# A change to a kernel

A Trainium2 kernel in raw Bass for eight cores. Each change is traced through the code before it is run; then its result is given, and at the end why.

## The inputs

From the reference program:

~~~python
kernel_name = 'mk_sandwich_d1_jaxref_1024_98165c'
def setup_inputs(seed: int = 0):
    np.random.seed(seed)
    _w = jnp.asarray
    def _L0_attn_setup():
        import jax, jax.numpy as jnp
        import numpy as np
        DIM = 1024
        STATE_DIM = 256
        SEL_HIDDEN = 512
        BATCH = 4
        SEQ = 4096
        key = jax.random.key(seed)
        ks = jax.random.split(key, 6)
        x = jax.random.normal(ks[0], (BATCH, SEQ, DIM), dtype=jnp.float32)
        W_in = jax.random.normal(ks[1], (STATE_DIM, DIM), dtype=jnp.float32) / np.sqrt(DIM)
        W_sel_in = jax.random.normal(ks[2], (SEL_HIDDEN, DIM), dtype=jnp.float32) / np.sqrt(DIM)
        W_sel_out = jax.random.normal(ks[3], (4 * STATE_DIM, SEL_HIDDEN), dtype=jnp.float32) / np.sqrt(SEL_HIDDEN)
        W_out = jax.random.normal(ks[4], (DIM, STATE_DIM), dtype=jnp.float32) / np.sqrt(STATE_DIM)
        d_param = jnp.ones((STATE_DIM,), dtype=jnp.float32)
        return {'x': x, 'W_in': W_in, 'W_sel_in': W_sel_in, 'W_sel_out': W_sel_out, 'W_out': W_out, 'd_param': d_param}
    _L0_attn_in = _L0_attn_setup()
    def _L0_ffn_setup():
        import jax, jax.numpy as jnp
        import numpy as np
        B, S, D_MODEL, D_HIDDEN = (4, 2048, 1024, 4096)
        def act_quant(x):
            scale = 127.0 / jnp.clip(jnp.max(jnp.abs(x), axis=-1, keepdims=True), 1e-05)
            return jnp.clip(jnp.round(x * scale), -128, 127) / scale
        def weight_quant(w):
            scale = 1.0 / jnp.clip(jnp.mean(jnp.abs(w)), 1e-05)
            return jnp.clip(jnp.round(w * scale), -1, 1) / scale
        def bit_linear(x, w):
            xq = x + jax.lax.stop_gradient(act_quant(x) - x)
            wq = w + jax.lax.stop_gradient(weight_quant(w) - w)
            return jnp.einsum('bsd,hd->bsh', xq, wq)
        def depthwise_conv1d(x_bcl, w, b):
            y = jax.lax.conv_general_dilated(x_bcl, w, window_strides=(1,), padding=[(1, 1)], dimension_numbers=('NCH', 'OIH', 'NCH'), feature_group_count=x_bcl.shape[1])
            return y + b[None, :, None]
        key = jax.random.key(seed)
        ks = jax.random.split(key, 5)
        lim1 = 1.0 / np.sqrt(D_MODEL)
        lim2 = 1.0 / np.sqrt(D_HIDDEN)
        limc = 1.0 / np.sqrt(3.0)
        return {'x': jax.random.normal(ks[0], (B, S, D_MODEL), dtype=jnp.float32), 'w1': jax.random.uniform(ks[1], (D_HIDDEN, D_MODEL), jnp.float32, -lim1, lim1), 'conv_w': jax.random.uniform(ks[2], (D_HIDDEN, 1, 3), jnp.float32, -limc, limc), 'conv_b': jax.random.uniform(ks[3], (D_HIDDEN,), jnp.float32, -limc, limc), 'w2': jax.random.uniform(ks[4], (D_MODEL, D_HIDDEN), jnp.float32, -lim2, lim2)}
    _L0_ffn_in = _L0_ffn_setup()
    _d = {
        "L0_attn_x": _L0_attn_in["x"],
        "L0_attn_W_in": _L0_attn_in["W_in"],
        "L0_attn_W_sel_in": _L0_attn_in["W_sel_in"],
        "L0_attn_W_sel_out": _L0_attn_in["W_sel_out"],
        "L0_attn_W_out": _L0_attn_in["W_out"],
        "L0_attn_d_param": _L0_attn_in["d_param"],
        "L0_ffn_w1": _L0_ffn_in["w1"],
        "L0_ffn_conv_w": _L0_ffn_in["conv_w"],
        "L0_ffn_conv_b": _L0_ffn_in["conv_b"],
        "L0_ffn_w2": _L0_ffn_in["w2"],
    }
    _x0 = _d["L0_attn_x"]
    _d["L0_attn_x"] = jax.random.normal(jax.random.fold_in(jax.random.key(seed), 1), (8, 4096, 1024), dtype=_x0.dtype)
    del _x0
    return _d
~~~

## The kernel

This version passes the check below. Parts that the changes do not touch are left out, as marked.

~~~python
import numpy as np
import concourse.bass as bass
import concourse.mybir as mybir
from contextlib import ExitStack
from concourse.bass_utils import run_bass_kernel_spmd
from concourse.alu_op_type import AluOpType as OP
F32 = mybir.dt.float32
BF16 = mybir.dt.bfloat16
F8 = mybir.dt.float8e4
I16 = mybir.dt.int16
AF = mybir.ActivationFunctionType
AX = mybir.AxisListType.X
D = 1024
T_TOK = 4096
HD = 4096
NST = 256
SEL = 512
EPS = 1e-5
RC = 12582912.0
NG = 32
NB = 16
NF = 8
NXS = 10
NH4 = 72
LAG = 6
NW = 32 * NF
KEPT1 = (11, 12, 13, 14, 15)
KEPT2 = {1: 5, 2: 6, 0: 4}
_R1 = [(1, p) for p in KEPT1 + tuple(range(11))]
_S2 = [(2, p) for p in list(range(3, 16)) + list(KEPT2)]
ORDER = ([(0, p) for p in range(16)] + _R1[:2] + [t_ for i in range(14) for t_ in (_R1[2 + i], _S2[i])]
         + _S2[14:] + [(3, p) for p in range(16)])
NK = len(ORDER)
LAST_SUM = (15, max(k for k in range(NK) if ORDER[k][0] == 2))
N_SUM = [sum(h in (0, 2) for h, _ in ORDER[:k + 1]) for k in range(NK)]
N_RND = [sum(h in (1, 3) for h, _ in ORDER[:k + 1]) for k in range(NK)]
N_H = NG + 7
N_SLOT = NW + 32 + LAG + 8
FIRST = 35
SEQ = [("H", H) for H in range(FIRST)]
_n = 0
for _H in range(FIRST, N_H):
    SEQ += [("n", _n), ("n", _n + 1), ("n", _n + 2), ("H", _H)]
    _n += 3
SEQ += [("n", n) for n in range(_n, N_SLOT)]
def places():
    at, k = {}, 0
    for kind, i in SEQ:
        if kind == "H" and i >= FIRST:
            on = ""
        elif kind == "H":
            on = "c" if i < 1 else "a" if i == 8 or i > 24 else "ac"
        else:
            on = "a" if i % 4 == 2 else ""
        for pos in on:
            if k <= NK:
                at[(kind, i, pos)] = k
                k += 1
    return at
PLACES = places()
WHEN = {PLACES[(kind, i, pos)]: min(i, FIRST) if kind == "H" else FIRST + i / 3
        for kind, i, pos in PLACES}
def buffers():
    kept, last, out = {}, [-1] * 7, []
    for k, (h, p) in enumerate(ORDER):
        free = None
        if h % 2 and (h, p) in kept:
            b = kept.pop((h, p))
        else:
            if h == 2 and p in KEPT2:
                may = [KEPT2[p]]
            elif h == 3:
                may = [5, 6] + [4] * (p < 7) + [3] * (p < 10)
            else:
                may = (0, 1, 2, 3) if (h, p) in ((1, 9), (1, 10)) else range(7)
            b = min((i for i in may if i not in kept.values()), key=lambda i: last[i])
            free = last[b]
        if (h == 0 and p in KEPT1) or (h == 2 and p in KEPT2):
            kept[(h + 1, p)] = b
        last[b] = k
        out.append((b, free))
    return out
BUFS = buffers()
N_LOAD = [sum(b == BUFS[k][0] and free is not None for b, free in BUFS[:k + 1]) for k in range(NK)]
def build_program():
    nc = bass.Bass("TRN2", target_bir_lowering=False)
    x_h = nc.dram_tensor("x", [T_TOK, D], F32, kind="ExternalInput").ap()
    winT_h = nc.dram_tensor("winT", [128, 8 * NST], F32, kind="ExternalInput").ap()
    wselT_h = nc.dram_tensor("wselT", [128, 8 * SEL], F32, kind="ExternalInput").ap()
    wsoT_h = nc.dram_tensor("wsoT", [128, 4 * D], F32, kind="ExternalInput").ap()
    woutT_h = nc.dram_tensor("woutT", [128, 2 * D], F32, kind="ExternalInput").ap()
    w1T_h = nc.dram_tensor("w1T", [128, 8 * HD], F32, kind="ExternalInput").ap()
    w2T_h = nc.dram_tensor("w2T", [128, 32 * D], F32, kind="ExternalInput").ap()
    dp_h = nc.dram_tensor("dp", [128, 2], F32, kind="ExternalInput").ap()
    cw_h = nc.dram_tensor("cw", [128, 96], F32, kind="ExternalInput").ap()
    cb_h = nc.dram_tensor("cb", [128, 32], F32, kind="ExternalInput").ap()
    out_h = nc.dram_tensor("out", [T_TOK, D], F32, kind="ExternalOutput").ap()
    place = [(nc.sbuf_base + 31) // 32 * 32]
    size = {F32: 4, BF16: 2, F8: 1}
    def sb(name, cols, dt):
        at = place[0]
        place[0] = at + (cols * size[dt] + 31) // 32 * 32
        return nc.alloc_sbuf_tensor_at(name, [128, cols], dt, offset=at)
    w1q = sb("w1q", 8 * HD, F8)
    w2q_at = place[0]
    w2q = sb("w2q", 32 * D, F8)
    identf = sb("identf", 128, F32)
    identb = sb("identb", 128, BF16)
    ones = sb("ones", 128, F32)
    dp2 = sb("dp2", 2, F32)
    cwt = sb("cwt", 96, F32)
    cbt = sb("cbt", 32, F32)
# ... lines 113 to 117 left out
    xqT0 = sb("xqT0", 4096, BF16)
    x2q = [sb("x2q%d" % k, D, F32) for k in range(2)]
    xqm = sb("xqm", D, BF16)
    both_end = place[0]
    winT = sb("winT_b", 8 * NST, BF16)
    wselT = sb("wselT_b", 8 * SEL, BF16)
    wsoT = sb("wsoT_b", 4 * D, BF16)
    xinT = [sb("xinT%d" % k, 8 * 256, BF16) for k in range(2)]
    assert place[0] == both_end + 28 * 1024
    woutT = sb("woutT_b", 2 * D, BF16)
    xn = [sb("xn%d" % k, D, BF16) for k in range(2)]
# ... lines 129 to 135 left out
    junk8 = sb("junk8", D, F8)
    assert place[0] <= both_end + 56 * 1024
    place[0] = both_end + 56 * 1024
    stg56 = [sb("stg%d" % k, 2 * D, F32) for k in (5, 6)]
    assert place[0] == both_end + NH4 * 1024
    stg4 = sb("stg4", 2 * D, F32)
    xs_at = place[0]
    xs = [sb("xs%d" % k, D, F32) for k in range(NXS)]
    a_end = place[0]
    place[0] = w2q_at
    stg = [sb("stg%d" % k, 2 * D, F32) for k in range(4)] + [stg4] + stg56
    assert place[0] <= w2q_at + 32 * D
    place[0] = both_end
    h4 = sb("h4", NH4 * 512, BF16)
    xqT = [xqT0, sb("xqT1", 4096, BF16)]
    place[0] = xs_at + 2 * 4 * D
    hp = sb("hp", 8 * 514, BF16)
    bt = [sb("bt%d" % k, 1024, BF16) for k in range(2)]
    acc = sb("acc", 1024, BF16)
# ... lines 155 to 159 left out
    hxq = sb("hxq", 32, BF16)
    assert place[0] <= xs_at + 7 * 4 * D
    place[0] = xs_at + 7 * 4 * D
    yev = [sb("yev%d" % k, D, F32) for k in range(2)]
    assert a_end <= nc.sbuf_usable_end, (a_end, nc.sbuf_usable_end)
    sm_at = {}
    def cols(name, n):
        if name not in sm_at:
            sm_at[name] = (sum(w for _, w in sm_at.values()), n)
        at, w = sm_at[name]
        assert w == n and at + w <= 256
        return sm[:, at:at + n]
    st_ = ExitStack()
    with st_:
        sem = lambda name: st_.enter_context(nc.semaphore(name))
        ps = lambda name, n: st_.enter_context(nc.psum_tensor(name, [128, n], F32))
        d_w = [sem("d_w%d" % k) for k in range(5)]
        d_small = [sem("d_small%d" % k) for k in range(3)]
        d_x = [sem("d_x%d" % k) for k in range(NXS)]
        d_x2 = [sem("d_x2_%d" % k) for k in range(NXS)]
        d_stg = [sem("d_stg%d" % k) for k in range(7)]
        d_xq = [sem("d_xq%d" % k) for k in range(2)]
        d_out = [sem("d_out%d" % k) for k in range(2)]
        g_set = sem("g_set")
        v_set = sem("v_set")
        v_wo = sem("v_wo")
        a_wo = sem("a_wo")
        a_abs = sem("a_abs")
        v_rnd = sem("v_rnd")
        a_sgn = sem("a_sgn")
        v_wsum = sem("v_wsum")
        p_wsum = sem("p_wsum")
        v_mean = sem("v_mean")
        v_raw1 = sem("v_raw1")
        v_st1 = sem("v_st1")
        g_e1 = sem("g_e1")
        g_r1 = sem("g_r1")
# ... lines 197 to 277 left out
        def steps(H):
            gT, go = (in_range(H - d, NG) for d in (1, 6))
            bu_ = in_range((H - 3) // 2, NB) if H % 2 == 1 else None
            bg = in_range((H - 4) // 2, NB) if H % 2 == 0 else None
            br = in_range((H - 5) // 2, NB) if H % 2 == 1 else None
            return gT, go, bu_, bg, br
        def quant(H, d):
            i = H - d - 12
            return i // 4 if i % 4 == 0 and 0 <= i // 4 < 4 else None
        def stage(k):
            b = BUFS[k][0]
            return stg[b], d_stg[b], 16 * N_LOAD[k]
        W_ = 2 * D
        ring = lambda n: n % NH4
        pair = lambda n: h4[:, 512 * ring(n - 1):512 * ring(n - 1) + 1024]
        def piece(q):
            f, g, j = q // 16, (q % 16) // 4, q % 4
            c = ring(32 * f + 8 * j)
            return h43[:, c:c + 8, 128 * g:128 * (g + 1)]
        def rows(G):
            if G == 0:
                return 1, 128, 0
            if G == NG:
                return 0, 1, T_TOK - 1
            return 0, 128, 128 * G - 1
        n_mean = {}
        for (kind, H, pos), k in PLACES.items():
            if k in LAST_SUM:
                n_mean[H + 1] = ORDER[k][0] // 2
        with nc.Block() as block:
            @block.sync
            def _(sy):
                def load_x(g):
                    if g >= NG:
                        return
                    old = g - NXS
                    if old >= 0:
                        sy.wait_ge(d_x2[old % NXS], 16 * (old // NXS + 1))
                    sy.dma_start(out=slot(g)[:, :], in_=x_h[128 * g:128 * (g + 1), :]).then_inc(
                        d_x[g % NXS], 16)
                loads = [k for k in range(NK) if BUFS[k][1] is not None]
                def stage_weights(now):
                    while loads and WHEN[loads[0]] <= now + 3 and (
                            BUFS[loads[0]][1] < 0 or WHEN[BUFS[loads[0]][1]] <= now - 2):
                        k = loads.pop(0)
                        (h, p), free = ORDER[k], BUFS[k][1]
                        S_, s, _ = stage(k)
                        if free >= 0 and ORDER[free][0] in (0, 2):
                            sy.wait_ge(a_abs, N_SUM[free])
                        elif free >= 0:
                            sy.wait_ge(a_sgn, N_RND[free])
                        src = w1T_h if h < 2 else w2T_h
                        sy.dma_start(out=S_[:, :], in_=src[:, W_ * p:W_ * (p + 1)]).then_inc(s, 16)
                def load_x2q(g):
                    if g < NG:
                        if g >= 2:
                            sy.wait_ge(v_xq, g - 1)
                        sy.wait_ge(d_x2[g % NXS], 16 * (g // NXS + 1))
                        sy.dma_start(out=x2q[g % 2][:, :], in_=out_h[128 * g:128 * (g + 1), :]).then_inc(
                            d_xq[g % 2], 16)
                def half(H):
                    if 2 <= H < NG:
                        sy.wait_ge(v_st1, H - 1)
                    g = in_range(H - 7, NG)
                    if g is not None:
                        sy.wait_ge(v_x2, g + 1)
                        sy.dma_start(out=out_h[128 * g:128 * (g + 1), :], in_=slot(g)[:, :]).then_inc(
                            d_x2[g % NXS], 16)
                    load_x(H + 2)
                    gl = quant(H, -2)
                    if gl is not None:
                        load_x2q(gl)
                    if H == 34:
                        load_x2q(4)
                        load_x2q(5)
                    stage_weights(H)
                def ffn(n):
                    gq, r = 4 + n // 8, n % 8
                    if gq < NG and r == 5:
                        load_x2q(gq + 2)
                    stage_weights(FIRST + n / 3)
                sy.dma_start(out=dp2[:, :], in_=dp_h[:, :]).then_inc(d_small[0], 16)
                load_x(0)
                load_x(1)
                sy.dma_start(out=x2q[0][:, :], in_=woutT_h[:, 0:D]).then_inc(d_w[3], 16)
                sy.dma_start(out=x2q[1][:, :], in_=woutT_h[:, D:2 * D]).then_inc(d_w[4], 16)
                sy.dma_start(out=cwt[:, :], in_=cw_h[:, :]).then_inc(d_small[1], 16)
                sy.dma_start(out=cbt[:, :], in_=cb_h[:, :]).then_inc(d_small[2], 16)
                for kind, i in SEQ:
                    if kind == "H":
                        half(i)
                    else:
                        ffn(i)
                for k in range(2):
                    sy.wait_ge(d_out[k], 16 * len(range(k, NG + 1, 2)))
            @block.vector
            def _(v):
                v.wait_ge(g_set, 1)
                v.tensor_copy(identb[:, :], identf[:, :]).then_inc(v_set, 1)
                v.wait_ge(d_small[0], 16)
                v.tensor_scalar_mul(dp2[:, :], dp2[:, :], 0.5).then_inc(v_set, 1)
                def wout_means():
                    for n in range(2):
                        c = cols("wom%d" % n, 1)
                        v.wait_ge(d_w[3 + n], 16)
                        v.reduce_sum(c, x2q[n][:, :], AX).then_inc(v_wo, 1)
                        v.wait_ge(v_wo, 2 * n + 1)
                        v.tensor_scalar(c, c, -1.0 / D, None, OP.mult).then_inc(v_wo, 1)
                def ln1_stats(g):
                    X, both = slot(g), cols("bn1_%d" % (g % 2), 12)
                    v.wait_ge(d_x[g % NXS], 16 * (g // NXS + 1))
                    if g >= 2:
                        v.wait_ge(v_st1, g - 1)
                    v.bn_stats(both[:, 0:6], X[:, 0:512])
                    v.bn_stats(both[:, 6:12], X[:, 512:1024]).then_inc(v_raw1, 1)
                    v.wait_ge(v_raw1, g + 1)
                    v.bn_aggr(mv1[:, 2 * g:2 * g + 2], both).then_inc(v_st1, 1)
                def ln1_Tev(g):
                    b, s = g // 2, g % 2
                    dst = xinT[b % 2].ap().rearrange("p (k t) -> p k t", k=8)[:, :, 128 * s:128 * (s + 1)]
                    if b >= 2:
                        v.wait_ge(p_sel, b - 1)
                    v.wait_ge(p_t1, g + 1)
                    v.tensor_copy(dst, pT0b[:, :, :]).then_inc(v_t1, 1)
# ... lines 402 to 439 left out
                def out_res(g):
                    X = slot(g)
                    v.wait_ge(g_r2, g + 1)
                    v.wait_ge(a_xn, g + 1)
                    v.scalar_tensor_tensor(X[:, :], pO[:, :], cols("r2_%d" % (g % 2), 1), X[:, :],
                                           OP.mult, OP.add).then_inc(v_x2, 1)
                def ln3_center(g):
                    X = x2q[g % 2]
                    v.wait_ge(d_xq[g % 2], 16 * (g // 2 + 1))
                    v.tensor_scalar(X[:, :], X[:, :], mv1[:, 2 * g:2 * g + 1], None,
                                    OP.subtract).then_inc(v_cen, 1)
                def ln3_max(g):
                    v.wait_ge(v_cen, g + 1)
                    v.tensor_reduce(cols("mx%d" % (g % 2), 1), x2q[g % 2][:, :], AX, OP.max,
                                    apply_absolute_value=True).then_inc(v_mx, 1)
# ... lines 455 to 465 left out
                def quant_x(g):
                    if g:
                        v.wait_ge(p_t2, g)
                    v.wait_ge(a_k, g + 1)
                    v.tensor_scalar(xqm[:, :], x2q[g % 2][:, :], -RC, cols("g1%d" % (g % 2), 1),
                                    OP.add, OP.mult).then_inc(v_xq, 1)
                def weight_step(k):
                    if k < NK and k in LAST_SUM:
                        i = ORDER[k][0] // 2
                        v.wait_ge(a_abs, 16 * (i + 1))
                        v.reduce_sum(wsum[:, 64 * i + 32:64 * i + 33], wsum[:, 64 * i:64 * i + 16],
                                     AX).then_inc(v_wsum, 1)
                def weight_round(k):
                    if k >= NK or ORDER[k][0] in (0, 2):
                        return
                    h, p = ORDER[k]
                    S_, s, landed = stage(k)
                    v.wait_ge(s, landed)
                    v.wait_ge(v_mean, 2 if h == 1 else 5)
                    if BUFS[k][1] is None:
                        v.wait_ge(a_abs, N_SUM[ORDER.index((h - 1, p))])
                    v.tensor_scalar(S_[:, :], S_[:, :], wcons[:, h:h + 1], RC,
                                    OP.mult, OP.add).then_inc(v_rnd, 1)
                def mean_end(i):
# ... lines 490 to 494 left out
                    if i == 0:
                        v.wait_ge(d_small[1], 16)
                        v.wait_ge(v_mean, 2)
                        v.tensor_scalar(cwt[:, :], cwt[:, :], wcons[:, 0:1], None, OP.mult).then_inc(v_mean, 1)
                def half(H):
                    gT, go, bu_, bg, br = steps(H)
                    gs, gf, gk = quant(H, 0), quant(H, 1), quant(H, 2)
                    if H in n_mean:
                        mean_end(n_mean[H])
                    if H < NG:
                        ln1_stats(H)
                    if gT is not None:
                        ln1_Tev(gT)
                    if H == 2:
                        wout_means()
                    if ("H", H, "a") in PLACES:
                        weight_round(PLACES[("H", H, "a")])
                    if go is not None and go % 2 == 0:
                        out_stats(go)
                    if gk is not None:
                        quant_x(gk)
                    if gs is not None:
                        ln3_center(gs)
                        ln3_max(gs)
                    if gf is not None:
                        ln3_fin(gf)
                    if br is not None:
                        recur(br)
                    if go is not None:
                        out_res(go)
                    if br is not None:
                        gate(br)
                    for pos in "ac":
                        if ("H", H, pos) in PLACES:
                            weight_step(PLACES[("H", H, pos)])
                    if ("H", H, "c") in PLACES:
                        weight_round(PLACES[("H", H, "c")])
                def conv0(n):
# ... lines 533 to 535 left out
                    if n == 0:
                        v.wait_ge(p_ad, NB)
                        v.wait_ge(d_small[2], 16)
                    if n == 28:
                        v.wait_ge(p_o, NG)
# ... lines 541 to 543 left out
                    v.tensor_scalar(h43[:, ring(n), :], hp3[:, n % 8, 0:512], cwt[:, 3 * c:3 * c + 1],
                                    cbt[:, c:c + 1], OP.mult, OP.add).then_inc(v_ts, 1)
                def conv2(n):
                    c, H_ = n % 32, h43[:, ring(n), :]
                    v.wait_ge(v_ts, n + 1)
                    v.scalar_tensor_tensor(H_, hp3[:, n % 8, 2:514], cwt[:, 3 * c + 2:3 * c + 3], H_,
                                           OP.mult, OP.add).then_inc(v_stt, 1)
                def conv1(n):
                    i = n // 2
                    v.wait_ge(v_stt, n + 1)
                    v.wait_ge(a_bt, n + 1)
                    v.tensor_tensor(pair(n), pair(n), bt[i % 2][:, :], OP.add).then_inc(v_cv, 1)
# ... lines 556 to 568 left out
                def absmax_halves(f):
                    v.wait_ge(v_mxp, 16 * (f + 1))
                    if f:
                        v.wait_ge(p_am, f)
                    v.tensor_tensor(amax[:, :], acc[:, 0:512], acc[:, 512:1024], OP.max).then_inc(v_amax, 1)
                def scales(f):
                    mab, inv, s2, g2 = [cols("%s_%d" % (n, f % 2), 4) for n in ("mab2", "inv2", "sc2", "g2")]
                    v.wait_ge(p_am, f + 1)
                    v.tensor_reduce(mab, pT0b[:, 0:4, :], AX, OP.max).then_inc(v_s1, 1)
                    v.wait_ge(v_s1, f + 1)
                    v.tensor_scalar(mab, mab, 1e-5, None, OP.max).then_inc(v_s2, 1)
                    v.wait_ge(v_s2, f + 1)
                    v.reciprocal(inv, mab).then_inc(v_s3, 1)
                    v.tensor_scalar(g2, mab, wcons[:, 2:3], 1.0 / 127.0, OP.mult, OP.mult)
                    v.wait_ge(v_s3, f + 1)
                    v.tensor_scalar(s2, inv, 127.0, None, OP.mult).then_inc(v_sc, 1)
                def bcast(f):
                    if f >= 2:
                        v.wait_ge(v_q, 16 * (f - 1))
                    v.wait_ge(p_bc2, f + 1)
                    v.tensor_copy(bc2[f % 2][:, :], pT1[:, :]).then_inc(v_bc2, 1)
# ... lines 590 to 596 left out
                def quant_rnd(q):
                    v.wait_ge(v_qm, q + 1)
                    v.tensor_scalar(piece(q), piece(q), RC, -RC, OP.add, OP.add).then_inc(v_q, 1)
                def fin_stats(G):
                    np_ = 1 if G == NG else 128
                    pb, raw, mv = pairW2[G % 2], cols("bnF", 12), cols("mF", 2)
                    if G:
                        v.wait_ge(v_fs, G)
                    v.wait_ge(p_w2, 8 * G + 8 if G < NG else NW + 1)
                    v.bn_stats(raw[0:np_, 0:6], pb[0:np_, 0:512])
                    v.bn_stats(raw[0:np_, 6:12], pb[0:np_, 512:1024]).then_inc(v_rawF, 1)
                    if G:
                        v.wait_ge(g_fc, G)
                    v.wait_ge(v_rawF, G + 1)
                    v.bn_aggr(mv[0:np_, :], raw[0:np_, :]).then_inc(v_fs, 1)
                def last_hidden():
# ... lines 613 to 619 left out
                    v.wait_ge(v_l, 1)
                    v.tensor_tensor(X0, X0, cbt[:, :], OP.add).then_inc(v_l, 1)
                    v.wait_ge(v_l, 2)
                    v.tensor_tensor(X0, X0, X1, OP.add).then_inc(v_l, 1)
# ... lines 624 to 640 left out
                def ffn(n):
                    m = n - 32 - LAG
                    f1, s1 = n // 32, n % 32
                    gq, r = 4 + n // 8, n % 8
                    if ("n", n, "a") in PLACES:
                        weight_round(PLACES[("n", n, "a")])
                    if s1 == 4 and 1 <= f1 <= NF:
                        bcast(f1 - 1)
                    if gq < NG:
                        if r == 0:
                            ln3_center(gq)
                        if r == 1:
                            ln3_max(gq)
                        if r == 3:
                            ln3_fin(gq)
                        if r == 4:
                            quant_x(gq)
                    cv, mx = n - 1, n - 3
                    if m % 2 == 0 and 0 <= m // 2 + 1 < NW // 2:
                        quant_mul(m // 2 + 1)
                    if 0 <= cv < NW:
                        conv0(cv)
                    if m % 2 == 1 and 0 <= m // 2 + 1 < NW // 2:
                        quant_rnd(m // 2 + 1)
                    if 0 <= cv < NW:
                        conv2(cv)
                    if n % 2 == 0 and 0 <= mx < NW:
                        largest(mx)
                    if cv % 2 == 1 and 0 <= cv < NW:
                        conv1(cv)
                    if s1 == 2 and 1 <= f1 <= NF:
                        absmax_halves(f1 - 1)
                    if s1 == 3 and 1 <= f1 <= NF:
                        scales(f1 - 1)
                    if n == 31:
                        v.wait_ge(a_sgn, 32)
                    if m >= 8 and m % 8 == 0 and m // 8 - 1 < NG:
                        fin_stats(m // 8 - 1)
                    if n == NW + 2:
                        last_hidden()
                for kind, i in SEQ:
# ... lines 682 to 687 left out
            def _(a):
                def wout_center():
                    for n in range(2):
                        a.wait_ge(v_wo, 2 * n + 2)
                        a.activation(woutT[:, D * n:D * (n + 1)], x2q[n][:, :], AF.Identity,
                                     bias=cols("wom%d" % n, 1)).then_inc(a_wo, 1)
                a.wait_ge(g_set, 1)
                def ln1_xn(g):
                    if g >= 2:
                        a.wait_ge(p_t1, g - 1)
                    a.wait_ge(g_b1, g + 1)
                    a.activation(xn[g % 2][:, :], slot(g)[:, :], AF.Identity, bias=cols("b1_%d" % (g % 2), 1),
                                 scale=cols("r1_%d" % (g % 2), 1)).then_inc(a_xn, 1)
# ... lines 701 to 707 left out
                def u_ev(b):
                    if b >= 2:
                        a.wait_ge(v_du, b - 1)
                    a.wait_ge(p_u, b + 1)
                    a.activation(u_sb[b % 2][:, :], pT1[:, :], AF.Identity).then_inc(a_u, 1)
                def selh_ev(b):
                    if b:
                        a.wait_ge(p_ad, b)
                    a.wait_ge(p_sel, b + 1)
                    a.activation(selh[:, :], pF[:, 0:1024], AF.Silu).then_inc(a_selh, 1)
                def bc_ev(b):
                    if b:
                        a.wait_ge(v_ch, b)
                    a.wait_ge(p_bc, b + 1)
                    a.activation(bcg[:, :], pF[:, 0:1024], AF.Tanh).then_inc(a_bc, 1)
                def ad_ev(b):
                    if b:
                        a.wait_ge(v_y, b)
                    a.wait_ge(p_ad, b + 1)
                    a.activation(ad[:, :], pF[:, 1024:2048], AF.Tanh, scale=0.5).then_inc(a_ad, 1)
                def ln3_sq(g):
                    a.wait_ge(v_cen, g + 1)
                    if g:
                        a.wait_ge(p_t2, g)
                    a.activation(xqm[:, :], x2q[g % 2][:, :], AF.Square,
                                 accum_out=cols("ssq%d" % (g % 2), 1)).then_inc(a_sq, 1)
                def quant_k(g):
                    a.wait_ge(v_a1, g + 1)
                    a.activation(x2q[g % 2][:, :], x2q[g % 2][:, :], AF.Identity, bias=rcc,
                                 scale=cols("a1%d" % (g % 2), 1)).then_inc(a_k, 1)
                def quant_Tev(g, bank):
                    if g >= 8:
                        a.wait_ge(p_w1, 32 * (g // 4 - 1))
                    a.wait_ge(p_t2, g + 1)
                    i = D * (g % 4)
                    a.activation(xqT[g // 4 % 2][:, i:i + D].rearrange("p (k t) -> p k t", k=8), bank[:, :, :],
                                 AF.Identity).then_inc(a_t2, 1)
                def weight_step(k):
                    if k and ORDER[k - 1][0] in (1, 3):
                        h, p = ORDER[k - 1]
                        r = N_RND[k - 1] - 1
                        wq = w1q if h == 1 else w2q
                        a.wait_ge(v_rnd, r + 1)
                        if h == 3:
                            a.wait_ge(a_abs, 32)
                            a.wait_ge(a_sgn, r)
                        a.activation(wq[:, W_ * p:W_ * (p + 1)], stage(k - 1)[0][:, :], AF.Sign, bias=nrc,
                                     saturate=False).then_inc(a_sgn, 1)
                    if k < NK and ORDER[k][0] in (0, 2):
                        h, p = ORDER[k]
                        S_, s, landed = stage(k)
                        a.wait_ge(s, landed)
                        if h == 0:
                            to = w1q[:, W_ * p:W_ * (p + 1)]
                        elif p in KEPT2:
                            to = w2q[:, W_ * p:W_ * (p + 1)]
                            a.wait_ge(a_abs, N_SUM[k] - 1)
                        else:
                            to = S_[:, :]
                        a.activation(to, S_[:, :], AF.Abs, saturate=False,
                                     accum_out=wsum[:, 32 * h + p:32 * h + p + 1]).then_inc(a_abs, 1)
                def half(H):
                    gT, go, bu_, bg, br = steps(H)
                    gs, gf, gq = quant(H, 0), quant(H, 1), quant(H, 3)
                    if ("H", H, "a") in PLACES:
                        weight_step(PLACES[("H", H, "a")])
                    if go is not None and go % 2:
                        out_sq(go)
                    if bu_ is not None:
                        u_ev(bu_)
                    if bg is not None:
                        bc_ev(bg)
                    if H < NG:
                        ln1_xn(H)
                    if gs is not None:
                        ln3_sq(gs)
                    if ("H", H, "c") in PLACES:
                        weight_step(PLACES[("H", H, "c")])
                    if bu_ is not None:
                        selh_ev(bu_)
                    if bg is not None:
                        ad_ev(bg)
                    if H == 2:
                        wout_center()
                    if gf is not None:
                        quant_k(gf)
                    if gq is not None:
                        quant_Tev(gq, pT0b)
                def evac(n):
# ... lines 797 to 805 left out
                def tap1(n):
# ... lines 807 to 811 left out
                    a.activation(bt[i % 2][:, 512 * (n % 2):512 * (n % 2 + 1)], hp3[:, n % 8, 1:513], AF.Identity,
                                 scale=cwt[:, 3 * c + 1:3 * c + 2]).then_inc(a_bt, 1)
                def silu(n):
                    a.wait_ge(v_cv, n // 2 + 1)
                    a.activation(pair(n), pair(n), AF.Silu).then_inc(a_si, 1)
# ... lines 817 to 824 left out
                def ffn(n):
                    m = n - 32 - LAG
                    gq, r = 4 + n // 8, n % 8
                    if 0 <= n - 1 < NW:
                        tap1(n - 1)
                    if n % 2 == 1 and 0 <= n - 2 < NW:
                        silu(n - 2)
                    if n < NW:
                        evac(n)
                    if gq < NG:
                        if r == 1:
                            ln3_sq(gq)
                        if r == 3:
                            quant_k(gq)
                        if r == 6:
                            quant_Tev(gq, pT1b)
                    if ("n", n, "a") in PLACES:
                        weight_step(PLACES[("n", n, "a")])
                    if m >= 10 and m % 8 == 2 and (m - 10) // 8 < NG:
                        fin_apply((m - 10) // 8)
                    if n == NW + 2:
                        a.wait_ge(v_l, 3)
                        a.activation(hx[:, 0:32], hx[:, 0:32], AF.Silu).then_inc(a_l, 1)
# ... lines 848 to 854 left out
            def _(t):
# ... lines 856 to 869 left out
                def quant_T(g, bank):
                    t.wait_ge(v_xq, g + 1)
                    for c in range(8):
                        i = t.transpose(bank[:, c, :], xqm[:, 128 * c:128 * (c + 1)], identb[:, :])
                    i.then_inc(p_t2, 1)
                def usel_mm(b):
                    xT = xinT[b % 2]
                    if b == 0:
                        t.wait_ge(d_w[0], 16)
                    else:
                        t.wait_ge(a_u, b)
# ... lines 881 to 887 left out
                    if b == 0:
                        t.wait_ge(d_w[1], 16)
                    else:
                        t.wait_ge(a_bc, b)
# ... lines 892 to 904 left out
                def gates_mm(b):
                    if b == 0:
                        t.wait_ge(d_w[2], 16)
                    t.wait_ge(a_selh, b + 1)
                    four_gates(0, (2, 3, 4, 5)).then_inc(p_bc, 1)
# ... lines 910 to 935 left out
                def half(H):
                    gT, go, bu_, bg, br = steps(H)
                    gq = quant(H, 3)
                    if gT is not None:
                        ln1_T(gT, H)
                    if go is not None:
                        out_mm(go)
                    if gq is not None:
                        t.wait_ge(v_t1, gT + 1)
                        quant_T(gq, pT0b)
                    if bu_ is not None:
                        usel_mm(bu_)
                    if bg is not None:
                        gates_mm(bg)
                    for pos in "ac":
                        if ("H", H, pos) in PLACES:
                            weight_step(PLACES[("H", H, pos)], H)
                def w1_mm(n):
# ... lines 954 to 957 left out
                    if n == 0:
                        t.wait_ge(a_bc, NB)
                        t.wait_ge(a_u, NB)
                        t.wait_ge(v_t1, NG)
                        t.wait_ge(a_sgn, 16)
                    if n >= 2:
                        t.wait_ge(a_ev, n - 1)
# ... lines 965 to 968 left out
                def w2_mm(m):
                    f, g, j = m // 32, (m % 32) // 8, m % 8
                    G = m // 8
# ... lines 972 to 976 left out
                    if m < 8:
                        t.wait_ge(a_sgn, 16 + 2 * j + 2)
                    if G >= 2 and j == 0:
                        t.wait_ge(a_fa, G - 1)
# ... lines 981 to 987 left out
                def ffn(n):
                    m = n - 32 - LAG
                    f1, s1 = n // 32, n % 32
                    gq, r = 4 + n // 8, n % 8
                    if n < NW:
                        w1_mm(n)
                    if s1 == 3 and 1 <= f1 <= NF:
                        f = f1 - 1
                        t.wait_ge(v_amax, f + 1)
                        if f:
                            t.wait_ge(v_sc, f)
                        for g in range(4):
                            i = t.transpose(pT0b[:, g, :], amax[:, 128 * g:128 * (g + 1)], identb[:, :])
                        i.then_inc(p_am, 1)
                    if s1 == 4 and 1 <= f1 <= NF:
                        f = f1 - 1
                        s2 = cols("sc2_%d" % (f % 2), 4)
                        t.wait_ge(v_sc, f + 1)
                        t.wait_ge(a_t2, min(4 * f + 8, NG))
                        for g in range(4):
                            i = t.matmul(pT1[:, 128 * g:128 * (g + 1)], s2[:, g:g + 1].to_broadcast([128, 128]),
                                         identf[:, :], start=True, stop=True)
                        i.then_inc(p_bc2, 1)
                    if 0 <= m < NW:
                        w2_mm(m)
                    if m == NW:
                        pb = pairW2[NG % 2]
                        t.wait_ge(v_l, 11)
                        t.wait_ge(a_fa, NG - 1)
                        for c in range(32):
                            for jj in range(2):
                                i = t.matmul(pb[0:1, 512 * jj:512 * (jj + 1)], hxq[:, c:c + 1],
                                             w2q[:, D * c + 512 * jj:D * c + 512 * (jj + 1)],
                                             start=(c == 0), stop=(c == 31))
                        i.then_inc(p_w2, 1)
                    if gq < NG and r == 5:
                        t.wait_ge(a_t2, gq)
                        if f1:
                            t.wait_ge(v_bc2, f1)
                        quant_T(gq, pT1b)
                    if n == NW + 2:
                        t.wait_ge(v_sc, NF - 1)
                        t.wait_ge(v_l, 4)
                        t.matmul(pT0[0:1, 0:128], cols("mxx", 1), identf[:, :], start=True,
                                 stop=True).then_inc(p_l, 1)
                        t.wait_ge(v_bc2, NF - 1)
                        t.wait_ge(v_l, 8)
                        t.matmul(pT1[:, 0:1], ones[0:1, :], cols("scx", 1)[0:1, :], start=True,
                                 stop=True).then_inc(p_l, 1)
# ... lines 1037 to 1042 left out
            def _(g):
# ... lines 1044 to 1046 left out
                g.memset(ones[:, :], 1.0).then_inc(g_z, 1)
                g.wait_ge(g_z, 1)
                g.affine_select(identf[:, :], ones[:, :], [[1, 128]], OP.is_equal, 0.0,
                                base=0, channel_multiplier=-1).then_inc(g_set, 1)
                g.dma_start(out=winT[:, :], in_=winT_h[:, :]).then_inc(d_w[0], 16)
                g.dma_start(out=wselT[:, :], in_=wselT_h[:, :]).then_inc(d_w[1], 16)
                g.dma_start(out=wsoT[:, :], in_=wsoT_h[:, :]).then_inc(d_w[2], 16)
                def ln1_chain(i):
                    m1, v1 = mv1[:, 2 * i:2 * i + 1], mv1[:, 2 * i + 1:2 * i + 2]
                    e1, r1, b1 = [cols("%s_%d" % (n, i % 2), 1) for n in ("e1", "r1", "b1")]
                    g.wait_ge(v_st1, i + 1)
                    if i >= 2:
                        g.wait_ge(a_xn, i - 1)
                    g.tensor_scalar(e1, v1, EPS, None, OP.add).then_inc(g_e1, 1)
                    g.wait_ge(g_e1, i + 1)
                    g.tensor_tensor(r1, e1, nhalf, OP.pow).then_inc(g_r1, 1)
                    g.wait_ge(g_r1, i + 1)
                    g.tensor_scalar(b1, m1, r1, -1.0, OP.mult, OP.mult).then_inc(g_b1, 1)
                def out_chain(i):
                    r2, e2 = cols("r2_%d" % (i % 2), 1), cols("e2_%d" % (i % 2), 1)
                    if i % 2:
                        g.wait_ge(a_sq2, i // 2 + 1)
                        g.tensor_scalar(e2, cols("sq2", 1), 1.0 / D, EPS, OP.mult, OP.add).then_inc(g_e2, 1)
                    else:
                        g.wait_ge(v_st2, i // 2 + 1)
                        g.tensor_scalar(e2, cols("m2", 2)[:, 1:2], EPS, None, OP.add).then_inc(g_e2, 1)
                    g.wait_ge(g_e2, i + 1)
                    g.tensor_tensor(r2, e2, nhalf, OP.pow).then_inc(g_r2, 1)
                def ln3_chain(i):
                    e3, r3, ssq = [cols("%s%d" % (n, i % 2), 1) for n in ("e3", "r3", "ssq")]
                    g.wait_ge(a_sq, i + 1)
                    g.tensor_scalar(e3, ssq, 1.0 / D, EPS, OP.mult, OP.add).then_inc(g_e3, 1)
                    g.wait_ge(g_e3, i + 1)
                    g.tensor_tensor(r3, e3, nhalf, OP.pow).then_inc(g_r3, 1)
                def half(H):
                    gT, go, bu_, bg, br = steps(H)
                    gs = quant(H, 0)
                    if H < NG:
                        ln1_chain(H)
                    if go is not None:
                        out_chain(go)
                    if gs is not None:
                        ln3_chain(gs)
                def restore(s):
                    f, c, b = s // 8, 4 * (s % 8), 4 * (s % 2)
                    if s >= 2:
                        g.wait_ge(v_stt, 4 * s - 4)
                        g.wait_ge(a_bt, 4 * s - 4)
                    g.wait_ge(g_sv, max(s - 6, 1))
                    g.tensor_copy(hp3[:, b:b + 4, 0:2], hs4[:, (f + 1) % 2, c:c + 4, :]).then_inc(g_re, 1)
# ... lines 1097 to 1121 left out
                def add_out(G):
                    p0, p1, r0 = rows(G)
                    g.wait_ge(a_fa, G + 1)
                    g.dma_start(out=out_h[r0:r0 + p1 - p0, :], in_=yev[G % 2][p0:p1, :],
                                accum_op=OP.add).then_inc(d_out[G % 2], 16)
                def ffn(n):
                    m = n - 32 - LAG
                    gq, r = 4 + n // 8, n % 8
                    if n == 0:
                        for k in range(2, 7):
                            g.wait_ge(d_x2[k], 16 * len(range(k, NG, NXS)))
                        g.memset(hs4[:, 1, :, :], 0.0).then_inc(g_sv, 1)
                    if n < NW and n % 4 == 0:
                        restore(n // 4)
                    if gq < NG and r == 2:
                        ln3_chain(gq)
                    if n < NW and n % 4 == 3:
                        save(n // 4)
                    if m >= 8 and m % 8 == 0 and m // 8 - 1 < NG:
                        fin_chain(m // 8 - 1)
                    if m >= 11 and m % 8 == 3 and (m - 11) // 8 < NG:
                        add_out((m - 11) // 8)
# ... lines 1144 to 1153 left out
    def fm(w, nchunk):
        i, o = w.shape
        return np.ascontiguousarray(
            w.reshape(nchunk, 128, o).transpose(1, 0, 2).reshape(128, nchunk * o))
# ... lines 1158 to 1189 left out
~~~

## The check

Each version is built for the chip and then run in the instruction-level simulator with its race detector on. The run must end, and the outputs must be finite and agree with the reference within bounds. A version can fail by a data race, a semaphore race, a deadlock, NaN or inf, wrong values, a read of memory that it has not written, or a refusal by the build. The simulator fills memory that was never written with NaN and refuses most reads of bytes that still belong to an earlier tile.

## Change 1, to the kernel above

~~~diff
--- before.py
+++ after.py
@@ -24,12 +24,13 @@
 NH4 = 72
 LAG = 6
 NW = 32 * NF
-KEPT1 = (11, 12, 13, 14, 15)
-KEPT2 = {1: 5, 2: 6, 0: 4}
-_R1 = [(1, p) for p in KEPT1 + tuple(range(11))]
-_S2 = [(2, p) for p in list(range(3, 16)) + list(KEPT2)]
-ORDER = ([(0, p) for p in range(16)] + _R1[:2] + [t_ for i in range(14) for t_ in (_R1[2 + i], _S2[i])]
-         + _S2[14:] + [(3, p) for p in range(16)])
+KEPT1 = {0: 0, 1: 4, 2: 5, 3: 7, 4: 8, 5: 9, 6: 6, 7: 1}
+KEPT2 = {1: 5, 2: 6, 0: 4, 3: 1}
+_R1 = [(1, p) for p in list(KEPT1) + list(range(8, 16))]
+_S2 = [(2, p) for p in list(range(4, 16)) + list(KEPT2)]
+ORDER = ([(0, p) for p in list(range(8, 16)) + list(KEPT1)] + _R1[:3]
+         + [t_ for i in range(12) for t_ in (_R1[3 + i], _S2[i])] + _R1[15:] + _S2[12:]
+         + [(3, p) for p in range(16)])
 NK = len(ORDER)
 LAST_SUM = (15, max(k for k in range(NK) if ORDER[k][0] == 2))
 N_SUM = [sum(h in (0, 2) for h, _ in ORDER[:k + 1]) for k in range(NK)]
@@ -49,9 +50,9 @@
         if kind == "H" and i >= FIRST:
             on = ""
         elif kind == "H":
-            on = "c" if i < 1 else "a" if i == 8 or i > 24 else "ac"
+            on = "" if i < 1 else "a" if i < 3 or i % 3 == 0 or i == 11 else "ac"
         else:
-            on = "a" if i % 4 == 2 else ""
+            on = "a" if i % 3 == 2 else ""
         for pos in on:
             if k <= NK:
                 at[(kind, i, pos)] = k
@@ -61,18 +62,22 @@
 WHEN = {PLACES[(kind, i, pos)]: min(i, FIRST) if kind == "H" else FIRST + i / 3
         for kind, i, pos in PLACES}
 def buffers():
-    kept, last, out = {}, [-1] * 7, []
+    kept, last, out = {}, [-1] * 10, []
     for k, (h, p) in enumerate(ORDER):
         free = None
         if h % 2 and (h, p) in kept:
             b = kept.pop((h, p))
         else:
-            if h == 2 and p in KEPT2:
+            if h == 0 and p in KEPT1:
+                may = [KEPT1[p]]
+            elif h == 2 and p in KEPT2:
                 may = [KEPT2[p]]
             elif h == 3:
                 may = [5, 6] + [4] * (p < 7) + [3] * (p < 10)
+            elif (h, p) in ((1, 14), (1, 15), (2, 15)):
+                may = (0, 2, 3)
             else:
-                may = (0, 1, 2, 3) if (h, p) in ((1, 9), (1, 10)) else range(7)
+                may = range(7)
             b = min((i for i in may if i not in kept.values()), key=lambda i: last[i])
             free = last[b]
         if (h == 0 and p in KEPT1) or (h == 2 and p in KEPT2):
@@ -145,6 +150,9 @@
     place[0] = w2q_at
     stg = [sb("stg%d" % k, 2 * D, F32) for k in range(4)] + [stg4] + stg56
     assert place[0] <= w2q_at + 32 * D
+    place[0] = w2q_at - 24 * D
+    stg += [sb("stg%d" % k, 2 * D, F32) for k in (7, 8, 9)]
+    assert place[0] == w2q_at
     place[0] = both_end
     h4 = sb("h4", NH4 * 512, BF16)
     xqT = [xqT0, sb("xqT1", 4096, BF16)]
@@ -177,7 +185,7 @@
         d_small = [sem("d_small%d" % k) for k in range(3)]
         d_x = [sem("d_x%d" % k) for k in range(NXS)]
         d_x2 = [sem("d_x2_%d" % k) for k in range(NXS)]
-        d_stg = [sem("d_stg%d" % k) for k in range(7)]
+        d_stg = [sem("d_stg%d" % k) for k in range(10)]
         d_xq = [sem("d_xq%d" % k) for k in range(2)]
         d_out = [sem("d_out%d" % k) for k in range(2)]
         g_set = sem("g_set")
@@ -317,8 +325,9 @@
                         d_x[g % NXS], 16)
                 loads = [k for k in range(NK) if BUFS[k][1] is not None]
                 def stage_weights(now):
+                    ago = 2 if now < FIRST else 1
                     while loads and WHEN[loads[0]] <= now + 3 and (
-                            BUFS[loads[0]][1] < 0 or WHEN[BUFS[loads[0]][1]] <= now - 2):
+                            BUFS[loads[0]][1] < 0 or WHEN[BUFS[loads[0]][1]] <= now - ago):
                         k = loads.pop(0)
                         (h, p), free = ORDER[k], BUFS[k][1]
                         S_, s, _ = stage(k)
@@ -336,14 +345,19 @@
                         sy.dma_start(out=x2q[g % 2][:, :], in_=out_h[128 * g:128 * (g + 1), :]).then_inc(
                             d_xq[g % 2], 16)
                 def half(H):
-                    if 2 <= H < NG:
-                        sy.wait_ge(v_st1, H - 1)
+                    if H == 0:
+                        sy.wait_ge(d_w[1], 16)
+                    elif H < NG:
+                        sy.wait_ge(v_st1, H)
                     g = in_range(H - 7, NG)
                     if g is not None:
                         sy.wait_ge(v_x2, g + 1)
                         sy.dma_start(out=out_h[128 * g:128 * (g + 1), :], in_=slot(g)[:, :]).then_inc(
                             d_x2[g % NXS], 16)
-                    load_x(H + 2)
+                    if H < 6:
+                        load_x(H + 4)
+                    elif H >= 8:
+                        load_x(H + 2)
                     gl = quant(H, -2)
                     if gl is not None:
                         load_x2q(gl)
@@ -351,18 +365,19 @@
                         load_x2q(4)
                         load_x2q(5)
                     stage_weights(H)
+                    if H == 1:
+                        sy.dma_start(out=x2q[0][:, :], in_=woutT_h[:, 0:D]).then_inc(d_w[3], 16)
+                        sy.dma_start(out=x2q[1][:, :], in_=woutT_h[:, D:2 * D]).then_inc(d_w[4], 16)
+                        sy.dma_start(out=cwt[:, :], in_=cw_h[:, :]).then_inc(d_small[1], 16)
+                        sy.dma_start(out=cbt[:, :], in_=cb_h[:, :]).then_inc(d_small[2], 16)
                 def ffn(n):
                     gq, r = 4 + n // 8, n % 8
                     if gq < NG and r == 5:
                         load_x2q(gq + 2)
                     stage_weights(FIRST + n / 3)
                 sy.dma_start(out=dp2[:, :], in_=dp_h[:, :]).then_inc(d_small[0], 16)
-                load_x(0)
-                load_x(1)
-                sy.dma_start(out=x2q[0][:, :], in_=woutT_h[:, 0:D]).then_inc(d_w[3], 16)
-                sy.dma_start(out=x2q[1][:, :], in_=woutT_h[:, D:2 * D]).then_inc(d_w[4], 16)
-                sy.dma_start(out=cwt[:, :], in_=cw_h[:, :]).then_inc(d_small[1], 16)
-                sy.dma_start(out=cbt[:, :], in_=cb_h[:, :]).then_inc(d_small[2], 16)
+                for g in range(4):
+                    load_x(g)
                 for kind, i in SEQ:
                     if kind == "H":
                         half(i)
@@ -505,7 +520,7 @@
                         ln1_stats(H)
                     if gT is not None:
                         ln1_Tev(gT)
-                    if H == 2:
+                    if H == 4:
                         wout_means()
                     if ("H", H, "a") in PLACES:
                         weight_round(PLACES[("H", H, "a")])
@@ -748,8 +763,8 @@
                         r = N_RND[k - 1] - 1
                         wq = w1q if h == 1 else w2q
                         a.wait_ge(v_rnd, r + 1)
-                        if h == 3:
-                            a.wait_ge(a_abs, 32)
+                        a.wait_ge(a_abs, 16 if h == 1 else 32)
+                        if r:
                             a.wait_ge(a_sgn, r)
                         a.activation(wq[:, W_ * p:W_ * (p + 1)], stage(k - 1)[0][:, :], AF.Sign, bias=nrc,
                                      saturate=False).then_inc(a_sgn, 1)
@@ -757,10 +772,8 @@
                         h, p = ORDER[k]
                         S_, s, landed = stage(k)
                         a.wait_ge(s, landed)
-                        if h == 0:
-                            to = w1q[:, W_ * p:W_ * (p + 1)]
-                        elif p in KEPT2:
-                            to = w2q[:, W_ * p:W_ * (p + 1)]
+                        if p in (KEPT1 if h == 0 else KEPT2):
+                            to = (w1q if h == 0 else w2q)[:, 0:W_]
                             a.wait_ge(a_abs, N_SUM[k] - 1)
                         else:
                             to = S_[:, :]
@@ -787,7 +800,7 @@
                         selh_ev(bu_)
                     if bg is not None:
                         ad_ev(bg)
-                    if H == 2:
+                    if H == 4:
                         wout_center()
                     if gf is not None:
                         quant_k(gf)
@@ -1050,7 +1063,6 @@
                                 base=0, channel_multiplier=-1).then_inc(g_set, 1)
                 g.dma_start(out=winT[:, :], in_=winT_h[:, :]).then_inc(d_w[0], 16)
                 g.dma_start(out=wselT[:, :], in_=wselT_h[:, :]).then_inc(d_w[1], 16)
-                g.dma_start(out=wsoT[:, :], in_=wsoT_h[:, :]).then_inc(d_w[2], 16)
                 def ln1_chain(i):
                     m1, v1 = mv1[:, 2 * i:2 * i + 1], mv1[:, 2 * i + 1:2 * i + 2]
                     e1, r1, b1 = [cols("%s_%d" % (n, i % 2), 1) for n in ("e1", "r1", "b1")]
@@ -1083,6 +1095,8 @@
                     gs = quant(H, 0)
                     if H < NG:
                         ln1_chain(H)
+                    if H == 1:
+                        g.dma_start(out=wsoT[:, :], in_=wsoT_h[:, :]).then_inc(d_w[2], 16)
                     if go is not None:
                         out_chain(go)
                     if gs is not None:
~~~

### Trace

1. The diff in order.
   - KEPT1 becomes a map of piece to slot, KEPT2 gains 3: 1; ORDER is rebuilt.
   - `places()` gets new positions. `buffers()` covers ten slots.
   - Slots 7 to 9 lie on w1q's last 24 KiB, with three new `d_stg` semaphores.
   - Sync: the `ago` rule, half(H) waits, `load_x` four ahead, wout/cw/cb loads at H=1.
   - DVE and ACT: wout work moves from H=2 to H=4.
   - ACT `weight_step`: the Sign waits on `a_abs` 16/32 and `a_sgn` r. The kept Abs writes scratch at columns 0:W_ of w1q or w2q.
   - GpSimd: the wsoT load moves to H=1.

2. ORDER by hand.
   - k0..7 = (0,8..15); k8..15 = (0,0..7); k16..18 = (1,0..2).
   - k19..42 alternate (1,3),(2,4) through (1,14),(2,15); k43 = (1,15).
   - k44..47 = (2,1),(2,2),(2,0),(2,3); k48..63 = (3,0..15).
   - NK = 64. LAST_SUM = (15, 47), and k48 is the first h=3 round.

3. Slots by hand.
   - k0..6 take 0..6; k7 takes 0.
   - k8..15 take 0,4,5,7,8,9,6,1. Only slots 7, 8 and 9 have free = -1 there.
   - k20 takes 2, k22 takes 3, k24 takes 0.
   - Later k41 takes 2, k42 takes 3, k43 takes 0.
   - k44..47 take 5,6,4,1, which are kept for k49, k50, k48 and k51. k52 takes 3 and k53 takes 4.
   - No load or kept pair conflicts.

4. Does a Sign into w1q hit a live slot 7, 8 or 9? Slot 7 is pieces 4..7, slot 8 pieces 8..11, slot 9 pieces 12..15. (1,3) reads slot 7 before (1,4) writes piece 4. (1,4) reads slot 8 before (1,8) writes it, and (1,5) reads slot 9 before (1,12). `a.wait_ge(a_sgn, r)` with r equal to all earlier Signs orders each pair. The scratch at columns 0:2048 is piece 0, and `a.wait_ge(a_abs, 16 if h == 1 else 32)` precedes (1,0). Closed.

5. Is the w2q scratch clean? Columns 0:W_ of w2q are the first 2 KiB of slot 0. In `weight_step(44)` the Sign of k43 reads slot 0. The Abs of k44 then writes those bytes, waiting only for its load and for `a_abs` N_SUM-1, neither of which implies that Sign. This is a write after a read on one engine. The Trainium skill calls ScalarE's queue strict FIFO, yet its text on VectorE shows that program order alone does not order every same-engine hazard. This stays a possible race, at H=29 if PLACES puts k44 there.

6. PLACES by hand. H0 none; H1 k0; H2 k1; H3 k2; H4 k3,4; H5 k5,6; H6 k7; H7 k8,9; H8 k10,11; H9 k12; H10 k13,14; H11 k15 alone; H12 k16. Then H13 k17,18; H14 k19,20; H15 k21; H16 k22,23; H17 k24,25; H18 k26; H19 k27,28; H20 k29,30; H21 k31; H22 k32,33; H23 k34,35; H24 k36; H25 k37,38; H26 k39,40; H27 k41; H28 k42,43; H29 k44,45; H30 k46; H31 k47 at "a" and k48 at "c"; H32 k49,50; H33 k51; H34 k52,53. The ffn places are n=2 (k54), 5, up to n=29 (k63) and n=32 (k64).

7. First mean: k15 sits at H11, so `n_mean[H + 1]` puts `mean_end(0)` at H12. k16 is (1,0), rounded at H12 "a", after `mean_end` opens that half. Closed.

8. Second mean: k47 sits at H31, so `mean_end(1)` runs only at the start of VectorE's half(32). But k48 = (3,0) sits at ("H", 31, "c"). VectorE's half(31) ends with `if ("H", H, "c") in PLACES: weight_round(PLACES[("H", H, "c")])`. For h = 3 that executes `v.wait_ge(v_mean, 2 if h == 1 else 5)`. Can `v_mean` be 5 by then? In `mean_end(0)` the cwt scaling waits for 2 and adds one, giving 3. The first lines of `mean_end` are left out, but the wait for 5 protects `wcons[:, 3:4]`, which belongs to the second mean. The remaining increments come from `mean_end(1)`, later in this same VectorE stream. The wait stands in front of its own producer.

9. Check against the earlier layout. There k47 lay at H24 "c" and k48 at H25 "a". `mean_end(1)` opened half(25), before the "a" round, so the wait was met. The new table special-cases 11 but not 31. The stall does not depend on timing.

10. What the stall takes along: sync at H=32 needs `v_x2` 26, from `out_res(25)` in VectorE half(31), which is before the wait, so it proceeds a little further. ACT's `weight_step(49)` needs `v_rnd` 17, which the stuck `weight_round(48)` would give. No other engine increments `v_mean` in the printed lines.

11. Remaining places.
   - `n == 31`: VectorE waits for `a_sgn` 32, whose last Sign is at ACT n=32 after tap1(31) and evac(32). Printed lines give no dependency from those back on VectorE past n=31; tap1 and evac are partly left out.
   - `load_x`: four up front, H+4 for H<6 (groups 4..9), then H+2 from H=8 (group 10 onward). Every group loads once. Group 10 waits for `d_x2[0]`, issued at H=7. Closed.
   - wout: the x2q loads at H=1 are read at H=4 through `d_w[3]` and `d_w[4]`. The first x2q reuse is `load_x2q(0)` at H=10. Closed by distance in the chain through `v_st1`.
   - wsoT lands through `d_w[2]`, which `gates_mm(0)` waits for. Closed.
   - Stg4 and xqT1 share bytes: the Sign of k53 at ACT n=2 precedes quant_Tev(4) at n=6, ordered through `a_k` and `p_t2`.

12. Ranking. The `v_mean` wait at VectorE half(31) is met on every schedule, because the engine waits for an increment that stands later in its own program. The scratch overlap of step 5 comes a little earlier and stays a possible race. The forecast is that the run stops in half(31) with VectorE waiting for `v_mean` 5.

Verdict before the run: it deadlocks (chance of passing: 5 in 100).

### Result

The version deadlocked.

~~~text
DeadlockException: Deadlock detected!
simulate(): machine quiescent with 5 timeline(s) still parked — deadlock:
  Core 0: DVE waits for PL, PL waits for ACT, ACT waits for SP, SP waits for DVE.
  Core 0: DVE is stuck at I-570 (EventSemaphore, just before kernel.py:459): g_r2 (Sem177) is 1 and must be >= 2. PL I-15711 (TensorTensor, kernel.py:1086) would add 1, but comes 3 instructions after I-15708, where PL is stuck; 30 more instructions would add to it.
  Core 0: PL is stuck at I-15708 (EventSemaphore, just before kernel.py:1081): a_sq2 (Sem173) is 0 and must be >= 1. ACT I-5213 (Activation, kernel.py:721) would add 1, but comes 5 instructions after I-5208, where ACT is stuck; 15 more instructions would add to it.
  Core 0: ACT is stuck at I-5208 (EventSemaphore, just before kernel.py:780): d_stg0 (Sem128) is 32 and must be >= 48. SP I-157 (DMACopy, kernel.py:339) would add 16, but comes 5 instructions after I-152, where SP is stuck; 4 more instructions would add to it.
  Core 0: SP is stuck at I-152 (EventSemaphore, just before kernel.py:355): v_x2 (Sem178) is 1 and must be >= 2. DVE I-572 (TensorScalarPtr, kernel.py:459) would add 1, but comes 2 instructions after I-570, where DVE is stuck; 30 more instructions would add to it.
  Core 0: PE is stuck at I-8890 (EventSemaphore, just before kernel.py:881): a_xn (Sem157) is 7 and must be >= 8. ACT I-5219 (Activation, kernel.py:714) would add 1, but comes 11 instructions after I-5208, where ACT is stuck; 24 more instructions would add to it.
~~~

## Trying a fix

Of the message's four-engine cycle: ACT needs `d_stg0` 48, the load of k8. The new `KEPT1` puts k8 = (0,0) in slot 0, which k7 has just used. `WHEN` of k7 is 6, so `stage_weights` issues that load only at now 8. ACT needs it at H7 "a", before `out_sq(1)` gives `a_sq2` 1. GpSimd then gives `g_r2` 2, VectorE `v_x2` 2, and only that lets sync into the rest of half(8). PE is a bystander. Every load needs two halves after its slot's last user. Giving piece 0 slot 2, last used by k2 at H3, supplies that and keeps the order. It also moves k43 to slot 2, off step 5's scratch. Step 8's self-wait at H31 is mended too: 31 keeps only "a", and 33 gains "c".

~~~diff
--- before.py
+++ after.py
@@ -25,5 +25,5 @@
 LAG = 6
 NW = 32 * NF
-KEPT1 = {0: 0, 1: 4, 2: 5, 3: 7, 4: 8, 5: 9, 6: 6, 7: 1}
+KEPT1 = {0: 2, 1: 4, 2: 5, 3: 7, 4: 8, 5: 9, 6: 6, 7: 1}
 KEPT2 = {1: 5, 2: 6, 0: 4, 3: 1}
 _R1 = [(1, p) for p in list(KEPT1) + list(range(8, 16))]
@@ -51,5 +51,5 @@
             on = ""
         elif kind == "H":
-            on = "" if i < 1 else "a" if i < 3 or i % 3 == 0 or i == 11 else "ac"
+            on = "" if i < 1 else "a" if i < 3 or (i % 3 == 0 and i != 33) or i in (11, 31) else "ac"
         else:
             on = "a" if i % 3 == 2 else ""
~~~

The load of k8 now goes out in sync's half(5), and every later load is issued no later than its own half. k48 moves to H32 "a", after `mean_end(1)`; from k52 on the places are unchanged, so the last Sign stays at n=32. The load of k53 moves to half(34), still in time. The left-out PE `weight_step` and `tap1` lines remain the main risk, since both means now fall in odd halves. Chance of passing: 77 in 100.

The patched version passed the check.

The run confirms that both waits are now met, k8's load and the `v_mean` wait for 5; the two edits ran only together, and the patched version was not run on a chip. It cures both faults, keeps the ten slots and the order, and gives up only the round at H31 "c", using H33 "c" instead. "Every load needs two halves" is too wide: `ago = 2 if now < FIRST else 1`. The forecast's worry over PE's `weight_step` and `tap1` rested on left-out lines.

## Why change 1 failed

An engine stuck at a wait does not reach the later instructions of its program, so a load must be issued ahead of any wait that depends, through other engines, on that load's consumer. Before the change k8 was (0,8) and took slot 1, last used by k1, so its load went out early.

The second fault, which is a recount that rests in part on the left-out lines of `mean_end`, was a wait before its own producer in one program; k47 at H24 "c" and k48 at H25 "a" had kept them in order.

A chip would hang likewise, since no wait depends on timing.

The trace in hindsight. The outcome was reached by a wrong cause. Step 3 decided it: it put k7 and k8 both in slot 0, then said "No load or kept pair conflicts" without testing in which half of the sync queue k8's load is issued.

Step 12: "the run stops in half(31) with VectorE waiting for `v_mean` 5" is false; it stopped in half(7). The fault of steps 8 and 9 recounts, but that run did not reach it, and no run showed it alone. Steps 8 and 11 touch left-out lines.

Step 5's doubt was not settled by the message. In the patched version k43 reads slot 2, and the last user of slot 0 before the scratch is the Abs of k42, which `a.wait_ge(a_abs, N_SUM[k] - 1)` covers. Step 11's order of the Sign of k53 before `quant_Tev(4)`, and its `n == 31` wait, were reached by the patched version, which passed with both as they stood.

To carry over. When a change pins pieces to staging slots and retimes them, compute for each reload the half in which the loading queue issues it, and check that no wait ahead of it there depends on the consumer that needs the load.
